# A change to a kernel

A Trainium2 kernel in raw Bass. Each change is traced through the code before it is run; then its result is given, and at the end why.

## The inputs

From the reference program:

~~~python
kernel_name = 'mk_adaln_d1_jaxref_r8_d1f5a4'
~~~

The reference program's inputs, by name, type and shape:

~~~text
L0_attn_x: float32 [2, 1024, 256]
L0_attn_Wq: float32 [256, 2048]
L0_attn_bq: float32 [2048]
L0_attn_Wk: float32 [256, 512]
L0_attn_bk: float32 [512]
L0_attn_Wv: float32 [256, 512]
L0_attn_bv: float32 [512]
L0_attn_Wo: float32 [2048, 256]
L0_attn_bo: float32 [256]
L0_ffn_w_gate: float32 [256, 8]
L0_ffn_w1: float32 [8, 256, 512]
L0_ffn_w3: float32 [8, 256, 512]
L0_ffn_w2: float32 [8, 512, 256]
L0_c: float32 [2, 256]
L0_wmod: float32 [256, 1536]
~~~

## The kernel

This version passes the check below. Parts that the changes do not touch are left out, as marked.

~~~python
import math
from contextlib import ExitStack
import numpy as np
import concourse.bass as bass
from concourse import mybir
from concourse.alu_op_type import AluOpType as ALU
B, S, E = 2, 1024, 256
NQ, NKV, HD = 16, 4, 128
HG = NQ // NKV
WINDOW = 64
NX, TOPK, INNER = 8, 2, 512
SOFTCAP, EPS = 30.0, 1e-5
P = 128
EC = E // P
TILES = S // P
ALL = B * TILES
TOKENS = B * S
HALF = TILES // 2
W_SCALE = 64.0
P_SCALE = 64.0
K_SCALE = 1.0 / math.sqrt(HD)
MASKED = -1e30
REGION = TOKENS + P
ROWS = NX * REGION + P
UNUSED_ROW = NX * REGION
SLOTS = 40
ROW = 2 * E + 2
SKIP = TOPK * TOKENS
HALVES = ALL // HALF
PER_HALF = NKV * HALF
UNITS = HALVES * PER_HALF
FIRST_SLOT, LAST_SLOT = -11, (HALVES - 1) * PER_HALF + 33
Q_AHEAD = 6
def ring_entries():
    at = {}
    for i, pair in enumerate([[("ln", 0, 0), ("ln", 0, 1)]]
                             + [[("k", 0, 2 * i), ("k", 0, 2 * i + 1)] for i in range(2)]
                             + [[("v", 0, 2 * i), ("v", 0, 2 * i + 1)] for i in range(2)]
                             + [[("q", 2 * i, 0), ("q", 2 * i + 1, 0)] for i in range(3)]):
        at[i - 9 if i else -10] = pair
    for k in range(UNITS - Q_AHEAD):
        at[k] = [("q", k + Q_AHEAD, 0)]
    for H in range(1, HALVES):
        first = PER_HALF * H
        for kind, slots in (("ln", (-17, -16)), ("v", (-13, -12, -11, -10)), ("k", (-7, -5, -4, -3))):
            for j, d in enumerate(slots):
                at.setdefault(first + d, []).append((kind, H, j))
    for H in range(HALVES):
        for d, e in ((23, ("lt", H, 0)), (24, ("lt", H, 1)), (26, ("lg", H, 0)), (30, ("rk", H, 0))):
            at.setdefault(PER_HALF * H + d, []).append(e)
    return at
RING = ring_entries()
assert max(map(len, RING.values())) <= 2
ORDER = [e for k in sorted(RING) for e in RING[k]]
ENTRIES = len(ORDER)
NTH = {e: n for n, e in enumerate(ORDER)}
VAL_AT = {e: n for n, e in enumerate(e for e in ORDER if e[0] == "v")}
ROPED = [e for e in ORDER if e[0] in "qk"]
SPLIT = [e for e in ORDER if e[0] in ("q", "k", "ln")]
NSPLIT = len(SPLIT)
ON_POOL = [e for k in sorted(RING) for e in RING[k] if e[0] in "qk" and k >= 0 and (e[0] == "k" or len(RING[k]) == 1)]
ON_VECTOR = [e for e in ROPED if e not in ON_POOL]
NZ, NA = 3, 4
NORMS = sorted([(FIRST_SLOT, "in", 0)] + [(PER_HALF * H - (19 if H == 1 else 22), "in", H) for H in range(1, HALVES)]
               + [(PER_HALF * H + 20, "out", H) for H in range(HALVES)])
NORM_AT = {slot: n for n, (slot, _, _) in enumerate(NORMS)}
X_ORDER = [0, 1, 2, 3, 4, 5, 6, 8, 10, 11, 12, 7, 9] + list(range(13, 3 * NX))
SPLIT_X = {59: [0], 60: [1], 61: [2], 62: [3], 63: [4], 64: [5, 6], 65: [7, 8], 66: [9, 10], 68: [11],
           69: [12, 13, 14], 73: [15, 16, 17]}
LATE_X = 18
assert sorted(X_ORDER) == list(range(3 * NX)) and sum(SPLIT_X.values(), []) == list(range(LATE_X))
ROPE_IN = 16 * 5
SMALL_IN = 16 * 11
POOL_READY = 7
def layer_kernel(nc, x, wq, bq, wk, bk, wv, bv, wo, bo, w_gate, w1, w3, w2, c_t, wmod,
# ... lines 76 to 78 left out
    ACT = mybir.ActivationFunctionType
    X = mybir.AxisListType.X
    routed = nc.dram_tensor("routed", [ROWS, ROW], f16).ap()
    results = nc.dram_tensor("results", [TOPK * TOKENS, E], f32).ap()
    with ExitStack() as ctx:
        def sb(name, shape, dt):
            return ctx.enter_context(nc.sbuf_tensor(name, shape, dt))
        def sem(name):
            return ctx.enter_context(nc.semaphore(name))
        PER_X = 6 * 1024
        region = sb("region", [P, NX * PER_X], f16)
        taken = [0]
        def carve(cols):
            at = taken[0]
            taken[0] += cols
            assert taken[0] <= NX * PER_X
            return region[:, at:at + cols]
# ... lines 96 to 99 left out
        KEYS = WINDOW + S
# ... lines 101 to 113 left out
        q_s = sb("q_s", [P, 2, 2, TILES, HG, 64], f16)
# ... lines 115 to 131 left out
        gates = sb("gates", [P, 4, B, E], f32)
# ... lines 133 to 146 left out
        G = [P, HALF, NX]
# ... lines 148 to 170 left out
        NST = 8
        def xst(n):
            return (stage, xstage, arot_stage, q_stage)[n % NST // 2][:, n % 2, :]
# ... lines 174 to 179 left out
        after = exps[:, 0, :, :].rearrange("p j n -> p (j n)")[:, 0:SLOTS * NX].rearrange(
            "p (s x) -> p s x", x=NX)
# ... lines 182 to 188 left out
        PAIRS = ALL // 2
        pair = region[:, 0:PAIRS * TOPK * 2 * E * 2].bitcast(f32).rearrange(
            "p (a k t n) -> p a k t n", a=PAIRS, k=TOPK, t=2)
        def bank(name):
            return ctx.enter_context(nc.psum_tensor(name, [P, 512], f32))
        ring = [bank("ring0"), bank("ring1")]
        score = [bank("score0"), bank("score1")]
        t_ps = bank("t_ps")
        o_ps = bank("o_ps")
        y_ps = [bank("y0"), bank("y1")]
        wmod_s = q_flat[:, 0:6144].bitcast(f32).rearrange("p (c n) -> p c n", c=EC)
        wide_c = probs[:, :, :, :].rearrange("p a j n -> p (a j n)")[:, 0:EC * B * P].rearrange(
            "p (c b n) -> p c b n", c=EC, b=B)
# ... lines 202 to 210 left out
        s_wmod_in = sem("wmod_in")
# ... lines 212 to 217 left out
        s_wide_done = sem("wide_done")
        s_mod_cols = sem("mod_cols")
        s_mod_wide = sem("mod_wide")
        s_wide_taken = sem("wide_taken")
# ... lines 222 to 228 left out
        s_wo_lo = sem("wo_lo")
# ... lines 230 to 237 left out
        s_rotated = sem("rotated")
        s_rotated_pool = sem("rotated_pool")
        s_split_hi = sem("split_hi")
# ... lines 241 to 296 left out
        def slot_list():
            return range(FIRST_SLOT, LAST_SLOT + 1)
        def norm_in(H):
            return xn if H == 0 else stage[:, 0, :].rearrange("p (t n) -> p t n", t=HALF)
        def tail_at(k, d):
            return next((H for H in range(HALVES) if k == PER_HALF * H + d), None)
        SPLIT_AT = {e: n for n, e in enumerate(SPLIT)}
        ROPED_AT = {e: n for n, e in enumerate(ROPED)}
        def rotated(e):
            return (s_rotated_pool, ON_POOL.index(e) + 1) if e in ON_POOL else (s_rotated, ON_VECTOR.index(e) + 1)
        def bias_of(e):
            kind, i, j = e
            return (i % PER_HALF) // HALF * HG + i % HG if kind == "q" else NQ + j
        def dest(e, s):
            kind, i, j = e
            src = arot[:, SPLIT_AT[e] % NA, :]
            if kind == "q":
                return (q_s[:, i // 4 % 2, s, :, i % 4, :], src.rearrange("p (t q) -> p t q", q=64))
            if kind == "k":
                return keys[:, j, s, WINDOW + 512 * (i % 2):WINDOW + 512 * (i % 2 + 1)], src
            return hT[:, s, j, 512 * (i % 2):512 * (i % 2 + 1)], src
        @block.sync
        def _(sp):
# ... lines 320 to 322 left out
            wmod_v = wmod.rearrange("(c p) n -> p c n", p=P)
            sp.dma_start(wmod_s[:, :, 0:512], wmod_v[:, :, 0:512]).then_inc(s_cols_in, 16)
            sp.dma_start(ident_f[:, :], ident).then_inc(s_ident_in, 16)
            sp.dma_start(wk_f, wk.rearrange("(c p) n -> p c n", p=P)).then_inc(s_wkv_in[0], 16)
# ... lines 327 to 330 left out
            sp.dma_start(wq_f, wq.rearrange("(c p) n -> p c n", p=P)).then_inc(s_wq_in, 16)
            sp.dma_start(wmod_s[:, :, 512:1536], wmod_v[:, :, 512:1536]).then_inc(s_wmod_in, 16)
            for dst, src in ((masks[:, :, :].bitcast(u16), mask_t), (ident_h[:, :], ident16),
                             (ident_b[:, :].bitcast(u16), identb),
# ... lines 335 to 343 left out
            for i in range(4):
                if i >= 2:
                    sp.wait_ge(s_wo_lo, i - 1)
                sp.dma_start(stage[:, i % 2, :].rearrange("p (h n) -> p h n", h=4),
                             wo[4 * i * HD:4 * (i + 1) * HD, :].rearrange("(h p) n -> p h n", p=P)
# ... lines 349 to 377 left out
            for e in range(NX):
                row = nc.sync.value_load(counts_i[0:1, e:e + 1], min_val=0, max_val=ROWS - P)
                sp.dma_start(routed[bass.ds(row, P), :], pad[:, :]).then_inc(s_pads_written, 16)
            sp.wait_ge(s_routed_rows, HALVES * TOPK * HALF * 16)
            sp.wait_ge(s_pads_written, 16 * (NX + 1))
            sp.wait_ge(s_slots_ready, 1)
            sp.wait_ge(s_expert_lo, 3 * NX - 2)
            def load_slot(i, a, first):
                row = nc.sync.value_load(slot_ri[0:1, bass.ds(i * 4 + a, 1)] if not isinstance(i, int)
                                         else slot_ri[0:1, a:a + 1], min_val=0, max_val=ROWS - P)
                if not first:
                    sp.wait_ge(s_y_written[a % 2], (i * 2 + a // 2 - 1) * 16)
                sp.dma_start(x_rows[:, a, :], routed[bass.ds(row, P), :]).then_inc(s_slot_in[a], 16)
# ... lines 391 to 399 left out
            for n in range(PAIRS):
                for k in range(TOPK):
                    sp.dma_start(pair[:, n, k, :, :], res_v[:, k, 2 * n:2 * n + 2, :]).then_inc(s_pair_in[n], 16)
            for n in range(PAIRS):
                sp.wait_ge(s_summed_up, n + 1)
# ... lines 405 to 407 left out
        def _(pe):
            mm = nc.tensor.matmul
            def three(out_ap, lhs, rhs, first, last):
                mm(out_ap, lhs(0), rhs(0), start=first, stop=False)
                mm(out_ap, lhs(0), rhs(1), start=False, stop=False)
                return mm(out_ap, lhs(1), rhs(0), start=False, stop=last)
            pe.wait_ge(s_cols_in, 16)
            pe.wait_ge(s_silu_done, 1)
            for v in range(4):
                for c in range(EC):
                    last = mm(score[0][:, B * v:B * (v + 1)], wmod_s[:, c, v * P:(v + 1) * P], silu_c[:, c, :],
                              start=(c == 0), stop=(c == EC - 1))
            last.then_inc(s_mod_cols, 1)
            def modulation():
                pe.wait_ge(s_wmod_in, 16)
                pe.wait_ge(s_wide_done, 1)
                for bb in range(B):
                    for half in range(2):
                        for c in range(EC):
                            last = mm((t_ps, o_ps, y_ps[0], y_ps[1])[2 * bb + half][:, :], wide_c[:, c, bb, :],
                                      wmod_s[:, c, 512 * (half + 1):512 * (half + 2)],
                                      start=(c == 0), stop=(c == EC - 1))
                        last.then_inc(s_mod_wide, 1)
            def entry(e):
                kind, i, j = e
                n = NTH[e]
                bank = ring[n % 2]
                if n >= 2:
                    pe.wait_ge(s_ring_freed, n - 1)
                if kind == "ln":
                    if i == 0:
                        pe.wait_ge(s_ident_in, 16)
                    pe.wait_ge(s_normed, i + 1)
                    for t in range(HALF):
                        last = nc.tensor.transpose(bank[:, t * P:(t + 1) * P], norm_in(i)[:, t, j * P:(j + 1) * P],
                                                   ident_f[:, :])
                elif kind in "kq":
                    half = i if kind == "k" else i // PER_HALF
                    cols = slice(half % 2 * 512, (half % 2 + 1) * 512)
                    if kind == "k":
                        w, at = wk_s, j * HD
                        if e == ("k", 0, 0):
                            pe.wait_ge(s_wkv_lo, 1)
                    else:
                        w, at = wq_s, bias_of(e) * HD
                        if i == 0:
                            pe.wait_ge(s_wq_lo, 2 * EC)
                    pe.wait_ge(s_split_lo, SPLIT_AT[("ln", half, 1)] + 1)
                    for c in range(EC):
                        last = three(bank[:, :], lambda s: w[:, s, c, at:at + HD],
                                     lambda s: hT[:, s, c, cols], c == 0, c == EC - 1)
                elif kind == "v":
                    at = (i % 2 * HALF + j) * P
                    rows = slice(at, at + P)
                    if e == ("v", 0, 0):
                        pe.wait_ge(s_wkv_lo, 2)
                    pe.wait_ge(s_split_lo, SPLIT_AT[("ln", i, 1)] + 1)
                    for c in range(EC):
                        last = three(bank[:, :], lambda s: hT[:, s, c, rows], lambda s: wv_s[:, s, c, :],
                                     c == 0, c == EC - 1)
                elif kind == "lt":
                    pe.wait_ge(s_h2_done, i + 1)
                    for t in range(2):
                        for c in range(EC):
                            last = nc.tensor.transpose(bank[:, (2 * t + c) * P:(2 * t + c + 1) * P],
                                                       xn[:, 2 * j + t, c * P:(c + 1) * P], ident_f[:, :])
                elif kind == "lg":
                    pe.wait_ge(s_ring_freed, NTH[("lt", i, 1)] + 1)
                    for t in range(HALF):
                        for c in range(EC):
                            at = (2 * (t % 2) + c) * P
                            last = mm(bank[:, t * NX:(t + 1) * NX], h2T[:, t // 2, at:at + P], wg_s[:, c, :],
                                      start=(c == 0), stop=(c == EC - 1))
                else:
                    pe.wait_ge(s_shifted_s, i + 1)
                    width = (HALF + 1) * NX
                    mm(bank[:, 0:width], lower_h[:, :], chosen[:, :, :].rearrange("p t n -> p (t n)"),
                       start=True, stop=False)
                    for t in range(HALF):
                        m = HALF - t
                        last = mm(bank[:, (t + 1) * NX:width].rearrange("p (t n) -> p t n", n=NX), ones_h[:, :],
                                  chosen[:, t:t + 1, :].to_broadcast([P, m, NX]), start=False, stop=(m == 1))
                last.then_inc(s_ring_filled, 1)
            def where(k):
                h = k // PER_HALF
                return h, k // HALF % NKV, HALF * (h % 2) + k % HALF
            def scores(k):
                h, g, t = where(k)
                if k >= 2:
                    pe.wait_ge(s_exped, k - 1)
                if k == 0:
                    pe.wait_ge(s_small_in, SMALL_IN)
                    pe.wait_ge(s_pool_ready, POOL_READY)
                if k % 4 == 0:
                    need = max(SPLIT_AT[("q", k + 3, 0)], SPLIT_AT[("k", h, g)])
                    pe.wait_ge(s_split_lo, need + 1)
                bank = score[k % 2]
                mm(bank[:, :], ident_b[:, :], masks[:, 1 if t == 0 else 0, :], start=True, stop=False)
                for blk in range(2):
                    for hp in range(2):
                        cols = bank[:, (2 * blk + hp) * P:(2 * blk + hp + 1) * P]
                        def kk(s):
                            if blk:
                                at = WINDOW + t * P
                                return keys[:, g, s, at:at + P]
                            v = keys[:, g, s, 0:P]
                            return bass.AP(v.tensor, v.offset + WINDOW + t * P,
                                           [list(v.ap[0]), [-WINDOW, 2], [1, WINDOW]])
                        def qq(s):
                            return q_s[:, k // 4 % 2, s, 2 * (t % HALF) + blk, 2 * hp:2 * hp + 2, :].rearrange(
                                "p h q -> p (h q)")
                        mm(cols, qq(0), kk(0), start=False, stop=False)
                        mm(cols, qq(0), kk(1), start=False, stop=False)
                        last = mm(cols, qq(1), kk(0), start=False, stop=(blk == 1 and hp == 1))
                last.then_inc(s_scored, 1)
            def transposed(k):
                pe.wait_ge(s_normalized, k + 1)
                if k == 0:
                    pe.wait_ge(s_wide_taken, 4)
                if k >= 1:
                    pe.wait_ge(s_pT_lo, k)
                for j in range(4):
                    last = nc.tensor.transpose(t_ps[:, j * P:(j + 1) * P], probs[:, k % 2, j, :], ident_f[:, :])
                last.then_inc(s_probs_t, 1)
            def attend(k):
                h, g, t = where(k)
                pe.wait_ge(s_pT_lo, k + 1)
                if k >= 1:
                    pe.wait_ge(s_att_lo, k)
                if k % PER_HALF == 0:
                    pe.wait_ge(s_vals_crossed[h % 2], (h // 2 + 1) * 64)
                o_v = o_ps[:, :].rearrange("p (h n) -> p h n", h=HG)
                for blk in range(2):
                    v = vals_of[blk]
# ... lines 542 to 546 left out
            def project(k):
# ... lines 548 to 550 left out
                if h >= 1 and g == 0 and u % 2 == 0:
                    pe.wait_ge(s_y_taken, 2 * h - 1 + u // 2)
                if k == 0:
                    pe.wait_ge(s_wo_lo, 4)
                cols = y_ps[u // 2][:, (u % 2) * E:(u % 2 + 1) * E]
                for n in range(HG):
                    for i, (sa, sw) in enumerate(((0, 0), (0, 1), (1, 0))):
                        last = mm(cols, att[:, k % 2, sa, n, :], wo_s[:, sw, g * HG + n, :],
                                  start=(g == 0 and n == 0 and i == 0 and u % 2 == 0),
                                  stop=(g == 3 and n == 3 and i == 2), skip_group_check=True)
                last.then_inc(s_projected, 1)
            for k in slot_list():
                if k == -5:
                    modulation()
                if 0 <= k < UNITS:
                    scores(k)
                for e in RING.get(k, ()):
                    entry(e)
                if 0 <= k - 1 < UNITS:
                    transposed(k - 1)
                if 0 <= k - 2 < UNITS:
                    attend(k - 2)
                if 0 <= k - 3 < UNITS:
                    project(k - 3)
            pe.wait_ge(s_expert_lo, 3 * NX)
            pe.wait_ge(s_slots_ready, 1)
            x_ps, it_ps, d_ps = ring[0], t_ps, o_ps
            x_ps_h = x_ps[:, :].bitcast(f16)
            def rows_t(s, i, a, first):
                pe.wait_ge(s_slot_in[a], (i + 1) * 16)
                if not first:
                    pe.wait_ge(s_xT_done, s)
                for q in range(4):
                    last = nc.tensor.transpose(x_ps_h[:, q * P:(q + 1) * P], x_rows[:, a, q * P:(q + 1) * P],
                                               ident_h[:, :])
                last.then_inc(s_xT_ps, 1)
            def up(s, a, early):
                e = nc.tensor.value_load(slot_xi[0:1, bass.ds(s, 1)] if not isinstance(s, int)
                                         else slot_xi[0:1, s:s + 1], min_val=0, max_val=NX - 1)
                pe.wait_ge(s_xT_done, s + 1)
                if not early:
                    pe.wait_ge(s_inner_done, s - 1)
                for w, (bank, done) in enumerate(((score[a % 2], s_up_ps), (y_ps[a % 2], s_gate_ps))):
                    for c in range(EC):
                        last = three(bank[:, :], lambda q: xT[:, a % 2, (2 * q + c) * P:(2 * q + c + 1) * P],
                                     lambda q: region[:, bass.ds(e * PER_X + ((2 * w + q) * EC + c) * INNER, INNER)],
                                     c == 0, c == EC - 1)
                    last.then_inc(done, 1)
            def inner_t(s, a, first):
                pe.wait_ge(s_inner_done, s + 1)
                if not first:
                    pe.wait_ge(s_innerT_lo, s)
                for q in range(4):
                    last = nc.tensor.transpose(it_ps[:, q * P:(q + 1) * P], inner[:, a % 2, q * P:(q + 1) * P],
                                               ident_f[:, :])
                last.then_inc(s_innerT_ps, 1)
            def down(s, a, first):
                e = nc.tensor.value_load(slot_xi[0:1, bass.ds(s, 1)] if not isinstance(s, int)
                                         else slot_xi[0:1, s:s + 1], min_val=0, max_val=NX - 1)
                pe.wait_ge(s_innerT_lo, s + 1)
                if not first:
                    pe.wait_ge(s_y_out, s)
                for c in range(INNER // P):
                    last = three(d_ps[:, 0:E], lambda q: innerT[:, a % 2, q, c * P:(c + 1) * P],
                                 lambda q: region[:, bass.ds(e * PER_X + 4 * 1024 + q * 1024 + c * E, E)],
                                 c == 0, c == INNER // P - 1)
                last.then_inc(s_down_ps, 1)
            def slot(i, a, head):
                s = i * 4 + a
                rows_t(s, i, a, head and a == 0)
                if not head or a >= 2:
                    down(s - 2, a - 2, head and a == 2)
                if not head or a >= 1:
                    inner_t(s - 1, a - 1, head and a == 1)
                up(s, a, head and a < 2)
# ... lines 626 to 634 left out
        def _(act):
            A = nc.scalar.activation
            act.wait_ge(s_c_in, 16)
            A(silu_c[:, :, :], c_s[:, :, :], ACT.Silu).then_inc(s_silu_done, 1)
            def split_wkv(i):
                act.wait_ge(s_wkv_in[i], 16)
                A((wk_s, wv_s)[i][:, 0], (wk_f, wv_f)[i], ACT.Copy, scale=(W_SCALE * K_SCALE, W_SCALE)[i]
                  ).then_inc(s_wkv_hi, 1)
            def split_wq(c):
                if c == 0:
                    act.wait_ge(s_wq_in, 16)
                for n in range(2):
                    A(wq_s[:, 0, c, n * 1024:(n + 1) * 1024], wq_f[:, c, n * 1024:(n + 1) * 1024],
                      ACT.Copy, scale=W_SCALE).then_inc(s_wq_hi, 1)
            def split_wo(i):
                act.wait_ge(s_wo_in[i % 2], 16 * (i // 2 + 1))
                A(wo_s[:, 0, 4 * i:4 * (i + 1), :], stage[:, i % 2, :].rearrange("p (h n) -> p h n", h=4),
                  ACT.Copy, scale=W_SCALE).then_inc(s_wo_hi, 1)
            split_wkv(0)
            split_wkv(1)
            act.wait_ge(s_scaled_bias, 1)
            def split_expert(n):
# ... lines 657 to 666 left out
                at = m // 3 * PER_X + m % 3 * 2048
                A(region[:, at:at + 1024], xst(n), ACT.Copy, scale=W_SCALE).then_inc(s_expert_hi, 1)
            def swap(e):
                r, n = ROPED_AT[e], NTH[e]
                act.wait_ge(s_ring_filled, n + 1)
                if r >= NZ:
                    before, value = rotated(ROPED[r - NZ])
                    act.wait_ge(before, value)
                col = bias_of(e)
                z = zrot[:, r % NZ, :]
                bank = ring[n % 2]
                A(z[0:64], bank[64:P, :], ACT.Identity, bias=bias_c[64:P, col:col + 1])
                A(z[64:P], bank[0:64, :], ACT.Identity, bias=bias_c[0:64, col:col + 1]).then_inc(s_swapped, 1)
            for k in slot_list():
                if 0 <= k - 2 < UNITS:
                    u = k - 2
                    act.wait_ge(s_probs_t, u + 1)
                    if u >= 2:
                        act.wait_ge(s_att_ps, u - 1)
                    A(pT[:, u % 2, 0, :], t_ps[:, :], ACT.Copy, scale=P_SCALE).then_inc(s_pT_hi, 1)
                if 0 <= k - 3 < UNITS:
                    u = k - 3
                    g = u // HALF % NKV
                    act.wait_ge(s_att_ps, u + 1)
                    if u >= 2:
                        act.wait_ge(s_projected, u - 1)
                    A(att[:, u % 2, 0].rearrange("p h n -> p (h n)"), o_ps[:, :], ACT.Identity,
                      bias=bias_c[:, NQ + NKV + g:NQ + NKV + g + 1]).then_inc(s_att_hi, 1)
                if 0 <= k < UNITS:
# ... lines 696 to 702 left out
                for e in RING.get(k, ()):
                    if e[0] in "qk":
                        swap(e)
                    elif e[0] == "v":
                        act.wait_ge(s_ring_filled, NTH[e] + 1)
                        if e[1] >= 2:
                            act.wait_ge(s_att_ps, PER_HALF * (e[1] - 1))
                            if e[1] % 2 == 0 and e[2] == 3:
                                act.wait_ge(s_att_ps, PER_HALF * (e[1] - 1) + 1)
                        A(vals[:, 0, e[1] % 2 * HALF + e[2], :], ring[NTH[e] % 2][:, :], ACT.Copy,
                          scale=1 / W_SCALE).then_inc(s_val_hi, 1)
                for e in RING.get(k - 1, ()):
                    if e in SPLIT_AT:
                        if e[0] == "ln":
                            act.wait_ge(s_ring_freed, NTH[e] + 1)
                        else:
                            turned_sum, value = rotated(e)
                            act.wait_ge(turned_sum, value)
                        if e[0] == "q" and e[1] >= 8:
                            act.wait_ge(s_scored, e[1] // 4 * 4 - 4)
                        if e[0] == "k" and e[1] >= 2:
                            last_use = (PER_HALF * (e[1] - 1) + HALF * e[2] if e[1] % 2 == 0
                                        else PER_HALF * (e[1] - 2) + HALF * e[2] + 3)
                            act.wait_ge(s_scored, last_use + 1)
                        dst, src = dest(e, 0)
                        A(dst, src, ACT.Copy).then_inc(s_split_hi, 1)
                if k in (-9, -8):
                    split_wq(k + 9)
                if -7 <= k < -3:
                    split_wo(k + 7)
                if k == -4:
                    for bb in range(B):
                        for v in range(2):
                            act.wait_ge(s_mod_wide, 2 * bb + v + 1)
                            A(gates[:, 2 * v:2 * v + 2, bb, :],
                              (t_ps, o_ps, y_ps[0], y_ps[1])[2 * bb + v][:, :].rearrange("p (v n) -> p v n", v=2),
                              ACT.Copy).then_inc(s_wide_taken, 1)
                h = tail_at(k, 23)
                if h is not None:
                    act.wait_ge(s_h2_done, h + 1)
                    if h:
                        act.wait_ge(s_routed_rows, h * 128)
                    A(pay[:, :, 0:E], xn[:, :, :], ACT.Copy).then_inc(s_pay_hi, 1)
                h = tail_at(k, 27)
                if h is not None:
                    act.wait_ge(s_ring_freed, NTH[("lg", h, 0)] + 1)
                    A(capped[:, :, :], logit[:, :, :], ACT.Tanh, scale=1 / SOFTCAP).then_inc(s_capped_s, 1)
                h = tail_at(k, 30)
                if h is not None:
# ... lines 752 to 757 left out
            def inner_hi(s, a, early):
                act.wait_ge(s_innerT_ps, s + 1)
                if not early:
                    act.wait_ge(s_down_ps, s - 1)
                A(innerT[:, a % 2, 0, :], t_ps[:, :], ACT.Copy).then_inc(s_innerT_hi, 1)
            def result(s, half, a, early):
                act.wait_ge(s_down_ps, s + 1)
                if not early:
                    act.wait_ge(s_y_written[a % 2], half * 16)
                A(y_s[:, a % 2, :], o_ps[:, 0:E], ACT.Copy, scale=1 / W_SCALE).then_inc(s_y_out, 1)
            def slot(i, a, head):
                s = i * 4 + a
                if not head or a >= 1:
                    inner_hi(s - 1, a - 1, head and a < 3)
                if not head or a >= 2:
                    result(s - 2, i * 2 + a // 2 - 1, a - 2, head)
                act.wait_ge(s_up_ps, s + 1)
                if not head or a >= 2:
                    act.wait_ge(s_inner_done, s - 1)
                A(silu_g[:, a % 2, :], score[a % 2][:, :], ACT.Silu, scale=1 / W_SCALE
                  ).then_inc(s_silu_g_done, 1)
# ... lines 779 to 793 left out
        def _(dve):
            V = nc.vector
            done = [0]
            def link(ins):
                done[0] += 1
                ins.then_inc(s_vector_step, 1)
                dve.wait_ge(s_vector_step, done[0])
            S_ = V.scalar_tensor_tensor
            dve.wait_ge(s_silu_done, 1)
            for c in range(EC):
                last = V.tensor_copy(wide_c[:, c], silu_c[:, c, :].unsqueeze(2).to_broadcast([P, B, P]))
            last.then_inc(s_wide_done, 1)
            def modulation_and_biases():
                dve.wait_ge(s_mod_cols, 1)
                V.tensor_copy(mod_c[:, 0:2, :], score[0][:, 0:4].rearrange("p (c b) -> p c b", b=B))
                V.tensor_scalar(mod_c[:, 2:4, :], score[0][:, 4:8].rearrange("p (c b) -> p c b", b=B), 1.0, None,
                                ALU.add)
                dve.wait_ge(s_rope_in, ROPE_IN)
                V.tensor_scalar(bias_c[:, 0:NQ], bias_c[:, 0:NQ], W_SCALE, None, ALU.mult)
                V.tensor_scalar(bias_c[:, NQ:NQ + NKV], bias_c[:, NQ:NQ + NKV], W_SCALE * K_SCALE, None, ALU.mult)
                V.tensor_scalar(bias_c[:, NQ + NKV:NQ + 2 * NKV], bias_c[:, NQ + NKV:NQ + 2 * NKV], P_SCALE,
                                None, ALU.mult).then_inc(s_scaled_bias, 1)
                dve.wait_ge(s_scaled_bias, 1)
            def split_wk():
                dve.wait_ge(s_wkv_hi, 1)
                S_(wk_s[:, 1], wk_f, W_SCALE * K_SCALE, wk_s[:, 0], ALU.mult, ALU.subtract).then_inc(s_wkv_lo, 1)
            def split_wv():
                dve.wait_ge(s_wkv_hi, 2)
                S_(wv_s[:, 1], wv_f, W_SCALE, wv_s[:, 0], ALU.mult, ALU.subtract).then_inc(s_wkv_lo, 1)
            def split_wq(c):
                for n in range(2):
                    dve.wait_ge(s_wq_hi, 2 * c + n + 1)
                    S_(wq_s[:, 1, c, n * 1024:(n + 1) * 1024], wq_f[:, c, n * 1024:(n + 1) * 1024], W_SCALE,
                       wq_s[:, 0, c, n * 1024:(n + 1) * 1024], ALU.mult, ALU.subtract).then_inc(s_wq_lo, 1)
            def split_wo(i):
                dve.wait_ge(s_wo_hi, i + 1)
                S_(wo_s[:, 1, 4 * i:4 * (i + 1), :], stage[:, i % 2, :].rearrange("p (h n) -> p h n", h=4), W_SCALE,
                   wo_s[:, 0, 4 * i:4 * (i + 1), :], ALU.mult, ALU.subtract).then_inc(s_wo_lo, 1)
            def form_gates(i):
                gv = gates_flat[:, (0, 3)[i // 4 % 2], :]
# ... lines 834 to 845 left out
                elif i % 4 == 2:
                    link(S_(absol, gv, -1.0, gv, ALU.mult, ALU.max))
                else:
                    link(S_(gv, absol, 0.25, sign, ALU.max, ALU.mult))
            def split_expert(n):
                dve.wait_ge(s_expert_hi, n + 1)
                at = X_ORDER[n] // 3 * PER_X + X_ORDER[n] % 3 * 2048
                S_(region[:, at + 1024:at + 2048], xst(n), W_SCALE, region[:, at:at + 1024],
                   ALU.mult, ALU.subtract).then_inc(s_expert_lo, 1)
            def xt(t, n=1):
                return x_flat[:, t * E:(t + n) * E]
            def statistics(n):
                _, which, H = NORMS[n]
                if which == "in":
                    dve.wait_ge(s_x_in[H], 16)
                else:
                    dve.wait_ge(s_y_done, 2 * H + 2)
                for i in range(HALF):
                    last = V.bn_stats(stats[:, i, :], xt(HALF * H + i))
                link(last)
                for i in range(HALF):
                    last = V.bn_aggr(mean_var[:, i, :], stats[:, i, :])
                link(last)
                V.tensor_scalar(var_eps[:, :], mean_var[:, :, 1], EPS, None, ALU.add).then_inc(s_variance, 1)
            def normalize(n):
                _, which, H = NORMS[n]
                dve.wait_ge(s_rstd_done, n + 1)
                if which == "in":
                    for i in range(HALF):
                        last = V.tensor_scalar(norm_in(H)[:, i, :], xt(HALF * H + i), mean_var[:, i, 0:1],
                                               rstd[:, i:i + 1], ALU.subtract, ALU.mult)
                    last.then_inc(s_normed, 1)
                else:
                    for i in range(HALF):
                        last = S_(xn[:, i, :], xt(HALF * H + i), mean_var[:, i, 0:1], gates[:, 2, H // 2, :],
                                  ALU.subtract, ALU.mult)
                    last.then_inc(s_scaled, 1)
            def modulate(H):
                dve.wait_ge(s_scaled, H + 1)
                for i in range(HALF):
                    last = S_(xn[:, i, :], xn[:, i, :], rstd[:, i:i + 1], gates[:, 1, H // 2, :], ALU.mult, ALU.add)
                last.then_inc(s_h2_done, 1)
            def take(e):
# ... lines 889 to 893 left out
                if kind in "kq":
                    col = bias_of(e)
                    half = (i if kind == "k" else i // PER_HALF) % 2
                    dve.wait_ge(s_swapped, ROPED_AT[e] + 1)
                    last = S_(arot[:, SPLIT_AT[e] % NA, :], bank[:, :], bias_c[:, col:col + 1],
                              cos_s[:, half * 512:(half + 1) * 512], ALU.add, ALU.mult)
                elif kind == "v":
                    dve.wait_ge(s_val_hi, VAL_AT[e] + 1)
                    t = i % 2 * HALF + j
                    last = S_(vals[:, 1, t, :], bank[:, :], 1 / W_SCALE, vals[:, 0, t, :],
                              ALU.mult, ALU.subtract)
                else:
                    dve.wait_ge(s_ring_filled, n + 1)
                    if kind == "ln":
# ... lines 908 to 920 left out
            def rotate(e):
                r, a = ROPED_AT[e], arot[:, SPLIT_AT[e] % NA, :]
                dve.wait_ge(s_turned, r + 1)
                dve.wait_ge(s_ring_freed, NTH[e] + 1)
                V.tensor_tensor(a, a, zrot[:, r % NZ, :], ALU.add).then_inc(s_rotated, 1)
            def low(e):
                dve.wait_ge(s_split_hi, SPLIT_AT[e] + 1)
                (hi, src), (lo, _) = dest(e, 0), dest(e, 1)
                V.tensor_tensor(lo, src, hi, ALU.subtract).then_inc(s_split_lo, 1)
            def residual(h, q):
                dve.wait_ge(s_projected, PER_HALF * h + 12 + 2 * q + 2)
                dve.wait_ge(s_residual, HALF * h + 2 * q + 2)
                ga2 = gates[:, 0, h // 2, :].unsqueeze(1).to_broadcast([P, 2, E])
                tmp2 = xn[:, 2 * q:2 * q + 2, :]
                V.tensor_tensor(tmp2, y_ps[q][:, :].rearrange("p (t n) -> p t n", t=2), ga2, ALU.mult
                                ).then_inc(s_y_taken, 1)
                dve.wait_ge(s_y_taken, 2 * h + q + 1)
                x2 = xt(HALF * h + 2 * q, 2).rearrange("p (t n) -> p t n", t=2)
                V.tensor_tensor(x2, x2, tmp2, ALU.add).then_inc(s_y_done, 1)
            def pick(one, score_ap):
                link(V.tensor_reduce(best[:, :], score_ap, X, ALU.max))
                link(V.tensor_tensor(key[:, :, :], score_ap, best[:, :].unsqueeze(2).to_broadcast(G),
                                      ALU.is_equal))
                link(V.tensor_tensor(key[:, :, :], key[:, :, :], rev_s[:, :].unsqueeze(1).to_broadcast(G),
                                      ALU.mult))
                link(V.tensor_reduce(gw[:, :], key[:, :, :], X, ALU.max))
                link(V.tensor_tensor(one[:, :, :], key[:, :, :], gw[:, :].unsqueeze(2).to_broadcast(G),
                                      ALU.is_equal))
            def gate_choice(h):
                dve.wait_ge(s_capped_s, h + 1)
                pick(one1, capped[:, :, :])
                V.tensor_tensor(shifted[:, :, :], capped[:, :, :], best[:, :].unsqueeze(2).to_broadcast(G),
                                ALU.subtract)
                link(S_(tmp[:, :, :], one1[:, :, :], -4.0, capped[:, :, :], ALU.mult, ALU.add))
            def second_choice(h):
                pick(one2, tmp[:, :, :])
                V.tensor_tensor(chosen[:, 0:HALF, :], one1[:, :, :], one2[:, :, :], ALU.add
                                ).then_inc(s_shifted_s, 1)
            def gate_weights(h):
                dve.wait_ge(s_gate_exp, h + 1)
                link(V.tensor_reduce(gsum[:, :], eg[:, :, :], X, ALU.add))
                link(V.reciprocal(ginv[:, :], gsum[:, :]))
                for k, one in enumerate((one1, one2)):
                    link(V.tensor_tensor(tmp[:, :, :], eg[:, :, :], one[:, :, :], ALU.mult))
                    link(V.tensor_reduce(gw[:, :], tmp[:, :, :], X, ALU.add))
                    link(V.tensor_tensor(weight[:, k, HALF * h:HALF * (h + 1)], gw[:, :], ginv[:, :],
                                          ALU.mult))
            def placing(h):
                if h:
                    dve.wait_ge(s_routed_rows, h * 128)
                for k, one in enumerate((one1, one2)):
                    link(V.tensor_tensor(tmp[:, :, :], place[:, :, :], one[:, :, :], ALU.mult))
                    link(V.tensor_reduce(gplace[:, :], tmp[:, :, :], X, ALU.add))
                    last = V.tensor_copy(rows_i[:, k, :], gplace[:, :])
                    if k == 0:
                        link(last)
                last.then_inc(s_placed, 1)
            def row_max(k):
                if 0 <= k < UNITS:
                    dve.wait_ge(s_scored, k + 1)
                    V.tensor_reduce(neg_max[:, k % 2, :], score[k % 2][:, :].rearrange("p (j n) -> p j n", j=4),
                                    X, ALU.max, negate=True).then_inc(s_maxed, 1)
            for k in slot_list():
# ... lines 984 to 991 left out
                if 0 <= k - 2 < UNITS:
                    u = k - 2
                    dve.wait_ge(s_pT_hi, u + 1)
                    S_(pT[:, u % 2, 1, :], t_ps[:, :], P_SCALE, pT[:, u % 2, 0, :], ALU.mult, ALU.subtract
                       ).then_inc(s_pT_lo, 1)
                if not hurry:
                    row_max(k)
                if 0 <= k - 3 < UNITS:
                    u = k - 3
                    g = u // HALF % NKV
                    dve.wait_ge(s_att_hi, u + 1)
                    S_(att[:, u % 2, 1].rearrange("p h n -> p (h n)"), o_ps[:, :],
                       bias_c[:, NQ + NKV + g:NQ + NKV + g + 1],
                       att[:, u % 2, 0].rearrange("p h n -> p (h n)"), ALU.add, ALU.subtract
                       ).then_inc(s_att_lo, 1)
                if not hurry:
                    for e in RING.get(k - 1, ()):
                        take(e)
                if 0 <= k < UNITS:
                    dve.wait_ge(s_exped, k + 1)
                    V.reciprocal(inv_sum[:, k % 2, :], row_sum[:, k % 2, :]).then_inc(s_summed, 1)
                for e in RING.get(k - 1, ()):
                    if e in ON_VECTOR:
                        rotate(e)
                for e in RING.get(k - 2, ()):
                    if e in SPLIT_AT:
                        low(e)
                if k == -9:
                    split_wv()
                if k in (-8, -7):
                    split_wq(k + 8)
                if -6 <= k < -2:
                    split_wo(k + 6)
                if k == FIRST_SLOT:
                    statistics(0)
                    normalize(0)
                elif k in NORM_AT:
                    statistics(NORM_AT[k])
                elif k - 1 in NORM_AT and k - 1 != FIRST_SLOT:
                    normalize(NORM_AT[k - 1])
                if -2 <= k < 3:
                    if k == -2:
                        dve.wait_ge(s_wide_taken, 4)
                        dve.wait_ge(s_small_in, SMALL_IN)
                    form_gates(2 * k + 4)
# ... lines 1037 to 1067 left out
            SG = [P, SLOTS, NX]
# ... lines 1069 to 1086 left out
            def inner_lo(s, a):
                dve.wait_ge(s_innerT_hi, s + 1)
                V.tensor_tensor(innerT[:, a % 2, 1, :], t_ps[:, :], innerT[:, a % 2, 0, :], ALU.subtract
                                ).then_inc(s_innerT_lo, 1)
# ... lines 1091 to 1120 left out
        def _(pool):
            Q = nc.gpsimd
# ... lines 1123 to 1129 left out
            def rsqrt(n):
                pool.wait_ge(s_variance, n + 1)
                Q.tensor_tensor(rstd[:, :], var_eps[:, :], power[:, :], ALU.pow).then_inc(s_rstd_done, 1)
            def set_places(h, c, rows):
                pool.wait_ge(s_pay_lo, h + 1)
                pool.wait_ge(s_placed, h + 1)
                if h + c and rows is pay:
                    pool.wait_ge(s_routed_rows, (2 * h + c) * 64)
                Q.tensor_copy(rows[:, :, 2 * E:ROW].bitcast(i32),
                              tok_s[:, c, HALF * h:HALF * (h + 1)].unsqueeze(2)).then_inc(s_place_set, 1)
            def route(h, c, rows, tiles):
                pool.wait_ge(s_place_set, 2 * h + c + 1)
                for i in tiles:
                    Q.indirect_dma_start(
                        routed, bass.IndirectOffsetOnAxis(ap=rows_i[:, c, i:i + 1].bitcast(u32), axis=0),
                        rows[:, i, :], None).then_inc(s_routed_rows, 16)
            for k in slot_list():
# ... lines 1147 to 1155 left out
                        pool.wait_ge(s_probs_t, k - 1)
                    Q.tensor_tensor(probs[:, k % 2], exps[:, k % 2],
                                    inv_sum[:, k % 2, :].unsqueeze(2).to_broadcast([P, 4, P]), ALU.mult
                                    ).then_inc(s_normalized, 1)
                for e in RING.get(k, ()):
                    if e in ROPED_AT:
                        r = ROPED_AT[e]
                        half = (e[1] if e[0] == "k" else e[1] // PER_HALF) % 2
                        z = zrot[:, r % NZ, :]
                        pool.wait_ge(s_swapped, r + 1)
                        Q.tensor_tensor(z, z, sin_s[:, half * 512:(half + 1) * 512], ALU.mult
                                        ).then_inc(s_turned, 1)
                if k == -6:
                    pool.wait_ge(s_wq_lo, 2 * EC)
                    Q.memset(valx[:, :, 0, :], 0.0).then_inc(s_pool_ready, 1)
                if k in NORM_AT:
                    rsqrt(NORM_AT[k])
                if 4 <= k % (2 * PER_HALF) < 4 + TILES and 0 <= k < UNITS:
                    b = k // (2 * PER_HALF)
                    t = b * TILES + k % (2 * PER_HALF) - 4
                    if t == b * TILES:
                        pool.wait_ge(s_gates_ready, 1)
                        pool.wait_ge(s_normed, 2 * b + 2)
                    Q.tensor_tensor(x_s[:, t, :], x_s[:, t, :], ga_bo[:, b, :], ALU.add).then_inc(s_residual, 1)
                if k == PER_HALF * (HALVES - 1) + 26:
                    pool.wait_ge(s_pay_lo, HALVES)
                    Q.tensor_copy(pay_again[:, :, 0:2 * E], pay[:, :, 0:2 * E])
                for d, c, tiles in ((32, 0, (0, 1)), (33, 0, (2, 3)), (35, 1, (0, 1)), (36, 1, (2, 3))):
                    if (h := tail_at(k, d)) is not None and h < HALVES - 1:
                        if tiles[0] == 0:
                            set_places(h, c, pay)
                        route(h, c, pay, tiles)
                if k == PER_HALF * (HALVES - 1) + 32:
                    set_places(HALVES - 1, 0, pay)
                    set_places(HALVES - 1, 1, pay_again)
                    route(HALVES - 1, 0, pay, range(HALF))
                    route(HALVES - 1, 1, pay_again, range(HALF))
            def scatter(s, a):
                pool.wait_ge(s_y_out, s + 1)
                Q.indirect_dma_start(results,
                                     bass.IndirectOffsetOnAxis(ap=x_rows[:, a, 2 * E:ROW].bitcast(u32), axis=0),
                                     y_s[:, a % 2, :], None, bounds_check=TOPK * TOKENS - 1, oob_is_err=False
                                     ).then_inc(s_y_written[s % 2], 16)
            for s in range(SLOTS):
                scatter(s, s % 4)
            for n in range(PAIRS):
                pool.wait_ge(s_mixed, n + 1)
                x2 = x_s[:, 2 * n:2 * n + 2, :]
                Q.tensor_tensor(x2, x2, pair[:, n, 0], ALU.add).then_inc(s_summed_up, 1)
def _pairs_last(a, heads):
    n = a.shape[-1]
    return a.reshape(a.shape[:-1] + (heads, HD // 2, 2)).swapaxes(-1, -2).reshape(a.shape[:-1] + (n,))
def _constants():
    bf16_bits = lambda v: (np.ascontiguousarray(v, np.float32).view(np.uint32) >> 16).astype(np.uint16)
    f32 = np.float32
    half = HD // 2
# ... lines 1212 to 1219 left out
    tile = lambda e, o: np.tile(np.hstack([e, e, o, o]), (2, 1))
# ... lines 1221 to 1229 left out
def kernel(**inputs):
# ... lines 1231 to 1245 left out
    for name, v in given.items():
        v = np.ascontiguousarray(v)
        arrays[f"in_{name}"] = v
        args[name] = nc.dram_tensor(f"in_{name}", v.shape, _mybir.dt.from_np(v.dtype), kind="ExternalInput").ap()
    out = nc.dram_tensor("out", (TOKENS, E), _mybir.dt.float32, kind="ExternalOutput").ap()
# ... lines 1251 to 1254 left out
~~~

## The check

Each version is built for the chip and then run in the instruction-level simulator with its race detector on. The run must end, and the outputs must be finite and agree with the reference within bounds. A version can fail by a data race, a semaphore race, a deadlock, NaN or inf, wrong values, a read of memory that it has not written, or a refusal by the build. The simulator fills memory that was never written with NaN and refuses most reads of bytes that still belong to an earlier tile.

## Change 1, to the kernel above

~~~diff
--- before.py
+++ after.py
@@ -29,17 +29,18 @@
 HALVES = ALL // HALF
 PER_HALF = NKV * HALF
 UNITS = HALVES * PER_HALF
-FIRST_SLOT, LAST_SLOT = -11, (HALVES - 1) * PER_HALF + 33
+FIRST_SLOT, LAST_SLOT = -9, (HALVES - 1) * PER_HALF + 33
 Q_AHEAD = 6
 def ring_entries():
     at = {}
-    for i, pair in enumerate([[("ln", 0, 0), ("ln", 0, 1)]]
-                             + [[("k", 0, 2 * i), ("k", 0, 2 * i + 1)] for i in range(2)]
-                             + [[("v", 0, 2 * i), ("v", 0, 2 * i + 1)] for i in range(2)]
-                             + [[("q", 2 * i, 0), ("q", 2 * i + 1, 0)] for i in range(3)]):
-        at[i - 9 if i else -10] = pair
+    for i, pair in enumerate([[("ln", 0, 0), ("ln", 0, 1)], [], [("k", 0, 0), ("v", 0, 0)],
+                              [("v", 0, 1), ("v", 0, 2)], [("v", 0, 3), ("q", 0, 0)], [("q", 1, 0), ("q", 2, 0)],
+                              [("q", 3, 0), ("q", 4, 0)], [("q", 5, 0)]]):
+        at[FIRST_SLOT + 1 + i] = pair
     for k in range(UNITS - Q_AHEAD):
         at[k] = [("q", k + Q_AHEAD, 0)]
+    for j, k in enumerate((1, 2, 7)):
+        at[k].append(("k", 0, j + 1))
     for H in range(1, HALVES):
         first = PER_HALF * H
         for kind, slots in (("ln", (-17, -16)), ("v", (-13, -12, -11, -10)), ("k", (-7, -5, -4, -3))):
@@ -418,16 +419,14 @@
                     last = mm(score[0][:, B * v:B * (v + 1)], wmod_s[:, c, v * P:(v + 1) * P], silu_c[:, c, :],
                               start=(c == 0), stop=(c == EC - 1))
             last.then_inc(s_mod_cols, 1)
-            def modulation():
-                pe.wait_ge(s_wmod_in, 16)
-                pe.wait_ge(s_wide_done, 1)
-                for bb in range(B):
-                    for half in range(2):
-                        for c in range(EC):
-                            last = mm((t_ps, o_ps, y_ps[0], y_ps[1])[2 * bb + half][:, :], wide_c[:, c, bb, :],
-                                      wmod_s[:, c, 512 * (half + 1):512 * (half + 2)],
-                                      start=(c == 0), stop=(c == EC - 1))
-                        last.then_inc(s_mod_wide, 1)
+            def modulation(i):
+                if i == 0:
+                    pe.wait_ge(s_wmod_in, 16)
+                    pe.wait_ge(s_wide_done, 1)
+                for c in range(EC):
+                    last = mm((t_ps, o_ps, y_ps[0], y_ps[1])[i][:, :], wide_c[:, c, i // 2, :],
+                              wmod_s[:, c, 512 * (i % 2 + 1):512 * (i % 2 + 2)], start=(c == 0), stop=(c == EC - 1))
+                last.then_inc(s_mod_wide, 1)
             def entry(e):
                 kind, i, j = e
                 n = NTH[e]
@@ -560,12 +559,12 @@
                                   stop=(g == 3 and n == 3 and i == 2), skip_group_check=True)
                 last.then_inc(s_projected, 1)
             for k in slot_list():
-                if k == -5:
-                    modulation()
                 if 0 <= k < UNITS:
                     scores(k)
                 for e in RING.get(k, ()):
                     entry(e)
+                if -5 <= k < -1:
+                    modulation(k + 5)
                 if 0 <= k - 1 < UNITS:
                     transposed(k - 1)
                 if 0 <= k - 2 < UNITS:
@@ -726,17 +725,16 @@
                             act.wait_ge(s_scored, last_use + 1)
                         dst, src = dest(e, 0)
                         A(dst, src, ACT.Copy).then_inc(s_split_hi, 1)
-                if k in (-9, -8):
-                    split_wq(k + 9)
-                if -7 <= k < -3:
-                    split_wo(k + 7)
-                if k == -4:
-                    for bb in range(B):
-                        for v in range(2):
-                            act.wait_ge(s_mod_wide, 2 * bb + v + 1)
-                            A(gates[:, 2 * v:2 * v + 2, bb, :],
-                              (t_ps, o_ps, y_ps[0], y_ps[1])[2 * bb + v][:, :].rearrange("p (v n) -> p v n", v=2),
-                              ACT.Copy).then_inc(s_wide_taken, 1)
+                if k in (-7, -6):
+                    split_wq(k + 7)
+                if -5 <= k < -1:
+                    split_wo(k + 5)
+                if -5 <= k < -1:
+                    bb, v = divmod(k + 5, 2)
+                    act.wait_ge(s_mod_wide, k + 6)
+                    A(gates[:, 2 * v:2 * v + 2, bb, :],
+                      (t_ps, o_ps, y_ps[0], y_ps[1])[k + 5][:, :].rearrange("p (v n) -> p v n", v=2),
+                      ACT.Copy).then_inc(s_wide_taken, 1)
                 h = tail_at(k, 23)
                 if h is not None:
                     act.wait_ge(s_h2_done, h + 1)
@@ -1016,12 +1014,12 @@
                 for e in RING.get(k - 2, ()):
                     if e in SPLIT_AT:
                         low(e)
-                if k == -9:
+                if k == -7:
                     split_wv()
-                if k in (-8, -7):
-                    split_wq(k + 8)
-                if -6 <= k < -2:
-                    split_wo(k + 6)
+                if k in (-6, -5):
+                    split_wq(k + 6)
+                if -4 <= k < 0:
+                    split_wo(k + 4)
                 if k == FIRST_SLOT:
                     statistics(0)
                     normalize(0)
@@ -1165,7 +1163,7 @@
                         pool.wait_ge(s_swapped, r + 1)
                         Q.tensor_tensor(z, z, sin_s[:, half * 512:(half + 1) * 512], ALU.mult
                                         ).then_inc(s_turned, 1)
-                if k == -6:
+                if k == -4:
                     pool.wait_ge(s_wq_lo, 2 * EC)
                     Q.memset(valx[:, :, 0, :], 0.0).then_inc(s_pool_ready, 1)
                 if k in NORM_AT:
~~~

### Trace

1. The diff, hunk by hunk.
 - Constants: `FIRST_SLOT` goes from -11 to -9. The prologue of `RING` becomes -8: ln00, ln01; -7: empty; -6: k00, v00; -5: v01, v02; -4: v03, q0; -3: q1, q2; -2: q3, q4; -1: q5. Entries k01, k02, k03 are appended at slots 1, 2, 7.
 - PE: `modulation(i)` does one bank (t_ps, o_ps, y0, y1) per call and increments `s_mod_wide`.
 - PE loop: `modulation(k + 5)` runs for k = -5..-2, after the ring entries instead of before them.
 - ACT: `split_wq` moves to -7, -6 and `split_wo` to -5..-2. The `gates` copies are spread over -5..-2, each waiting `s_mod_wide` for k+6 and incrementing `s_wide_taken`.
 - DVE: `split_wv` at -7, `split_wq` at -6, -5, `split_wo` at -4..-1.
 - Pool: the `valx` memset moves to k = -4.

2. Table check. HALVES = 16/4 = 4, PER_HALF = 16, UNITS = 64. For H = 1, ln lands at -1 and 0, v at 3, 4, 5, 6, k at 9, 11, 12, 13. Slot -1 holds q5, ln10; slot 0 holds q6, ln10's partner ln11; slot 1 q7, k01; slot 2 q8, k02; slot 7 q13, k03. No slot exceeds two, so `assert max(map(len, RING.values())) <= 2` holds. Every entry still occurs once.

3. Are the late keys ready in time? Unit 4 waits for max of SPLIT_AT of q7 and k01, both of slot 1, whose `low` runs on DVE at k = 3. Unit 8 needs k02 (low at 4) and q11 (slot 5, low at 7). Unit 12 needs k03 (slot 7, low at 9) and q15 (slot 9, low at 11). `pe.wait_ge(s_split_lo, need + 1)` covers both, since `SPLIT` follows the ring order. k01..k03 join `ON_POOL` while q7, q8, q13 go to `ON_VECTOR`. The counts in `rotated` come from those lists. Closed as far as printed.

4. Does the prologue hang? Ring numbers: ln 0, 1; k00 2; v00 3; v01 4; v02 5; v03 6; q0 7; q1 8; q2 9. PE at -5 runs v01 (freed ≥ 3) and v02 (freed ≥ 4), which DVE supplies by taking k00 and v00 at its k = -5. Those takes need ACT work of slot -6. ACT then waits `s_mod_wide` ≥ 1, issued by PE after v02. At -4, q0 needs freed ≥ 6, from the take of v02 in DVE's k = -4, and `s_wq_lo` ≥ 4 from DVE k = -5. SP's third wo load waits `s_wo_lo` ≥ 1, from DVE k = -4, and ACT needs that load only at -3. No cycle shows.

5. `stage[:, 0]` serves wo pieces 0 and 2 and `norm_in(1)`. DVE at k = -2 runs `split_wo(2)`, having waited `s_wo_hi` ≥ 3, and only then `normalize(1)`, since the norm slot is 16 - 19 = -3. ACT's read is behind the `s_wo_hi` wait. The DVE read precedes the DVE write, and the Trainium skill's Vector engine page says the next op does not start until the pipe empties. The later read, ln10 on PE, waits `s_normed` ≥ 2. This one holds.

6. The source of the modulation matmuls. `wmod_s = q_flat[:, 0:6144].bitcast(f32)`, arranged as c = 2 by n = 1536. The definition of `q_flat` is left out. The name and the f16 width of at least 6144 fit the flattened `q_s`, [2, 2, 8, 4, 64] = 8192 f16 per partition. On that reading, in f16 columns, `q_s[:, 0, 0]` is 0..2047, `q_s[:, 0, 1]` is 2048..4095 and `q_s[:, 1, 0]` is 4096..6143. Question: who writes `q_s` before the last modulation matmul has read it?

7. Addresses. `modulation(2)` has i % 2 = 0 and reads f32 columns 512..1023 of each c: f16 1024..2047 and 4096..5119. `modulation(3)` reads f16 2048..3071 and 5120..6143. The high part of q0 goes to `q_s[:, 0, 0, :, 0, :]`, that is t*256 + 0..63 for t = 0..7. For t = 4..7 that is 1024..1087, 1280..1343, 1536..1599, 1792..1855, all within what `modulation(2)` reads. The low part of q0 is at 2048 + t*256 + 0..63, and t = 0..3 lies within what `modulation(3)` reads.

8. Ordering. PE at k = -3: entries q1, q2, then `modulation(2)`. ACT at k = -3: `swap(q1)`, `swap(q2)` (the latter waits `s_ring_filled` ≥ 10), then for RING[-4] waits `rotated(q0)` and issues `A(dst, src, ACT.Copy)` for q0. Only afterwards comes `act.wait_ge(s_mod_wide, k + 6)` = 3. The last `s_mod_wide` value ACT had seen is 2, at k = -4. The fill of q2 is signalled by the matmul directly before `modulation(2)`, so it proves nothing about `modulation(2)`. The extra waits `if e[0] == "q" and e[1] >= 8` skip q0. The chain `rotated(q0)` comes from DVE after `s_turned` and `s_ring_freed` for q0; neither contains `s_mod_wide` ≥ 3.

9. Does DVE protect the low part? At k = -2, `low(q0)` waits only `s_split_hi`. The wait `dve.wait_ge(s_wide_taken, 4)` comes later in that same iteration, before `form_gates`. ACT issues the q0 split before copying gate bank 2, so `s_split_hi` does not carry `s_mod_wide` either. `modulation(3)` on PE at k = -2 stands after entries q3, q4. q3's wait is freed ≥ 9, satisfied by takes at DVE k = -2, before `low(q0)`; nothing orders the two the other way.

10. In the earlier version PE ran all four banks at -5, and ACT waited `s_mod_wide` up to 4 at k = -4, one slot before q0's split at -3. That guard covered the ACT writes, and the DVE low writes through `s_split_hi`. Spreading the copies removed it. The Trainium skill's overview says engines are ordered only by semaphores and that unsynced access to the same memory is a hazard.

11. Other operands. `wide_c` lives in `probs`, first overwritten by Pool at unit 0's normalization, well behind the modulation waits. t_ps is protected by `s_wide_taken` ≥ 4 in `transposed(0)`. Pool's memset waits `s_wq_lo` ≥ 4. These hold. Lines of `take` and the Pool rotation are left out and do not bear on step 8.

12. Forecast. The fault met first is the ACT write of q0's high part into `q_s` while `modulation(2)` may still be reading the same bytes as `wmod_s`, followed by `low(q0)` against `modulation(3)`. Both are unordered on every schedule, so a race detector should report a data race. Wrong gates would be the consequence if timing went badly. The remaining doubt is the unseen definition of `q_flat`.

Verdict before the run: it fails with a data race (chance of passing: 8 in 100).

### Result

The version failed with a data race.

~~~text
RaceCondition: Single-core race (core 0)
WRITE(q_s) without proper synchronization with prior op READ(q_s) which is PE instruction #69, but this WRITE is only synchronized with PE instructions through #68.
Prior Instruction I-554 :  PE Matmult out=[dt.float32@y0_set:[[512, 128], [1, 512]]] in=[dt.float32@q_s_set+512:[[4096, 128], [1, 512]], dt.float32@probs_set+128:[[1024, 128], [1, 128]]] start_tensor_calc=True stop_tensor_calc=False tile_size=(128, 128) tile_position=(0, 0) 
Current Instruction I-5408 : ACT Activation wait:S[rotated]>=2 out=[dt.float16@q_s_set:[[8192, 128], [256, 8], [1, 64]]] in=[dt.float32@arot_set+1536:[[2048, 128], [1, 512]], 0, 1, 0] func=ActivationFunctionType.Copy  update:S[split_hi]++1
~~~

## Trying a fix

Step 8 found it. ACT's write after S[rotated]>=2 is q0's high part; PE #69, at q_s+512 into y0, is the first matmul of `modulation(2)`. Waiting for four banks before q0 also covers step 9. The low loop closes a separate deadlock at `scores(0)`.

~~~diff
--- before.py
+++ after.py
@@ -724,4 +724,6 @@
                                         else PER_HALF * (e[1] - 2) + HALF * e[2] + 3)
                             act.wait_ge(s_scored, last_use + 1)
+                        if e == ("q", 0, 0):
+                            act.wait_ge(s_mod_wide, 4)
                         dst, src = dest(e, 0)
                         A(dst, src, ACT.Copy).then_inc(s_split_hi, 1)
@@ -1012,6 +1014,9 @@
                     if e in ON_VECTOR:
                         rotate(e)
-                for e in RING.get(k - 2, ()):
+                for e in RING.get(k - 2, ()) if k else ():
                     if e in SPLIT_AT:
+                        low(e)
+                if k == -1:
+                    for e in RING[-2]:
                         low(e)
                 if k == -7:
~~~

All `q_s` writes now follow the four banks. PE reaches `modulation(3)` using only the swaps that ACT issues before the new wait, so no cycle forms. Unpatched, `scores(0)` needs `low(q3)`, which DVE runs at k = 0 behind `s_exped` ≥ 1, itself behind `scores(0)`. Running both lows of RING[-2] at k = -1 breaks that cycle and keeps their order. Left-out aliases and waits remain the risk. Chance of passing: 82 in 100.

The patched version failed with a data race.

~~~text
RaceCondition: Single-core race (core 0)
WRITE(stage) without proper synchronization with prior op READ(stage) which is DVE instruction #56, but this WRITE is only synchronized with DVE instructions through #52.
Prior Instruction I-7052 : DVE TensorScalarPtr wait:S[wo_hi]>=3 out=[dt.float16@region_set+18432:[[49152, 128], [1, 1024]]] in=[dt.float32@stage_set:[[2048, 128], [1, 1024]], 64, dt.float16@region_set+14336:[[49152, 128], [1, 1024]]] op0=AluOpType.mult reverse0=False op1=AluOpType.subtract reverse1=False apply_transpose=False is_tensor_scalar_addr=False is_scalar_tensor_tensor=True is_tensor_tensor_scan=False negate_second_output=False  update:S[wo_lo]++1
[cut]
~~~

### A second try, on top of the first

The `q_s` race is gone and one it hid shows. DVE #56 is `split_wo(2)`, reading `stage[:, 0]` at k = -2. The writer is cut, but `normalize(1)`, next in that iteration, writes those columns through `norm_in(1)`. The count fits: takes of q1 and q2 #51 and #52, `rotate` twice #53 and #54, `low(q0)` #55, `split_wo(2)` #56; `rotate(q2)` waits for `s_ring_freed` from #52. Step 5 was wrong to let queue order stand for a semaphore. Moving `split_wo(2)` from k = -4 to -2 put it after `statistics(1)`, whose `link` waits had covered it. The write needs `s_wo_lo` ≥ 3. A wait in `normalize` keeps the new slots; piece 3 uses `stage[:, 1]`.

~~~diff
--- before.py
+++ after.py
@@ -871,4 +871,6 @@
                 _, which, H = NORMS[n]
                 dve.wait_ge(s_rstd_done, n + 1)
+                if which == "in" and H == 1:
+                    dve.wait_ge(s_wo_lo, 3)
                 if which == "in":
                     for i in range(HALF):
~~~

`split_wo(2)` precedes the wait in DVE's own stream and brings `s_wo_lo` to 3, so the wait cannot hang. The fourth increment is issued after it, so that is no semaphore race. Later `stage[:, 0]` halves do not meet wo pieces. The deadlock repair at `scores(0)` stays and has yet to be reached. What remains is another same-engine hazard, or a left-out line that leaned on the old slots. Chance of passing: 80 in 100.

The patched version passed the check.

The run confirms that the patched version orders the `q_s` and `stage` accesses; it was not run on a chip. The patch cures both races. Waiting for 4 is more than q0's high part needs, since of the four calls of `modulation` only those for 0 and 2 read bytes that it writes; ACT gives up starting that split and the third `gates` copy before `modulation(3)` ends. The moved `low` calls rest on printed order; no run tested them alone.

## Why change 1 failed

The rule for `q_s` is the Trainium skill's: engines synchronize only through semaphores. Before the change, ACT's wait for all four banks at k = -4 stood ahead of q0's split. A chip has the same hazard and could get wrong gates; that harm was not run.

The rule for `stage` is that queue order on DVE does not by itself prove an earlier read complete. The skill's Vector engine page gives the pipe flush as a start-to-start gap and lets an op that is not held start earlier. The checker asked for synchronization with the reader, and `s_wo_lo`, which the reader raises, gives it. The stale values that the page reports on one engine come from a read after a write. Here a write follows a read, and no run shows that a chip would let that write overtake the read.

For `scores(0)` the rule is that a wait may not depend on work queued behind its own result. By the printed lines, the change put q3 in slot -2, so its low part came at DVE k = 0 behind the waits for unit 0. Before, q3 was in slot -3 and its low part ran at k = -1. No run reached that deadlock.

The trace in hindsight. Step 8 decided the first race, with step 7's addresses. The guess about `q_flat` in step 6 is settled by the first message. The low-part race of step 9 was never reported by itself; the wait for 4 covers it through `s_split_hi`.

Step 5 is false in "This one holds": the second run reported the read by `split_wo(2)` as unprotected. Its quotation of the pipe flush leaves out that an op that is not held starts earlier.

Steps 3 and 4 are incomplete. Step 3 checks units 4, 8 and 12 but not unit 0, and step 4's "No cycle shows" does not reach the wait of `scores(0)` for q3's low part. The printed lines give a cycle there, which the patched version removes.

To carry over. When a batch of reads from an aliased buffer is spread over later slots, find the writes of the buffer's new use on each engine, the reader's own engine included, and check that semaphore waits before each, direct or through another engine, or an explicit drain on the reader's own engine, cover the last read of the bytes that it writes. When the table of slots shifts too, check the first consumer of each entry as well as the later ones.
